# Linear attention block, then a top-2 mixture-of-experts feed-forward layer

A Trainium2 kernel in raw Bass, and a series of changes to it. Each change is traced through the code, then its result is given.

Sixteen images pass through an attention stage whose steps are placed by slot: each engine's program walks `ticks()` and emits a step when `g` reaches that step's slot. The Pool queue then scatters each token's two expert rows from `xf_tok` into `rows_in` with indirect DMAs. The sync queue loads blocks of 256 rows and the matching expert weights into rings of six, and the tensor, scalar and vector engines run up, Gelu and down on them. Finished blocks go to `rows_out`; the Pool queue gathers them into `y_rows`, where they are weighted, added to `x1_tok`, transposed and stored. Semaphores with counts per image, tile or block order all of this, and `claim` guards reuse of the four PSUM banks of `ab`.

## The inputs

The reference program's inputs, by name, type and shape:

~~~text
x: float32 [16, 128, 32, 32]
L0_conv_W_qkv: float32 [384, 128]
L0_conv_W_out: float32 [128, 128]
L0_conv_b_out: float32 [128]
L0_conv_g_norm: float32 [128]
L0_conv_g_out: float32 [128]
L0_ffn_gate_w: float32 [128, 8]
L0_ffn_gate_b: float32 [8]
L0_ffn_W1: float32 [8, 128, 256]
L0_ffn_b1: float32 [8, 256]
L0_ffn_W2: float32 [8, 256, 128]
L0_ffn_b2: float32 [8, 128]
~~~

## The kernel

This version passes the check below. Parts that the changes do not touch are left out, as marked.

~~~python
from contextlib import ExitStack
import concourse.bass as bass
from concourse import mybir
ALU = mybir.AluOpType
ACT = mybir.ActivationFunctionType
X_AXIS = mybir.AxisListType.X
F32 = mybir.dt.float32
BF16 = mybir.dt.bfloat16
I32 = mybir.dt.int32
P = 128
BATCH, CH, TOK = 16, 128, 1024
TILES = TOK // P
HALF = TOK // 2
HT = HALF // P
HEADS, HEAD_DIM = 4, 32
EXPERTS, HIDDEN = 8, 256
KT = HIDDEN // P
LN_C_EPS, LN_T_EPS, RMS_EPS = 1e-6, 1e-5, 1e-12
GROUPS = (2,) * 8
MAX_GROUP = max(GROUPS)
FIRST = tuple(sum(GROUPS[:g]) for g in range(len(GROUPS)))
ROWS = 256
SUB = ROWS // P
BLOCKS = tuple(2 * TOK * size // ROWS + EXPERTS - 1 for size in GROUPS)
BLOCK0 = tuple(sum(BLOCKS[:g]) for g in range(len(GROUPS)))
MAX_BLOCKS, ALL_BLOCKS = max(BLOCKS), sum(BLOCKS)
MOST = MAX_GROUP * TOK // ROWS
CAP = MAX_GROUP * TOK + ROWS
REGION = EXPERTS * CAP + (EXPERTS - 1) * ROWS
WROW = 2 * HIDDEN + KT + CH + 2
B1_COL, B2_COL = 2 * HIDDEN, 2 * HIDDEN + KT
Q_COL, K_COL, V_COL = EXPERTS, EXPERTS + P, EXPERTS + 2 * P
QKV = V_COL + P
WIDE = P + EXPERTS
F_TILES = ((0, 1, 2), (3, 4, 5), (6, 7))
RING = 6
VALUES = 4
OUT_BUFS = 2
X1_RING, XF_RING, BACK_RING, YG_RING, OUT_RING = 8, 2, 3, 16, 4
PERIOD = 42
PACE = tuple((0.6, 0.6, 0.6, 0.8)[n] if n < 4 else 1.0 for n in range(BATCH))
START = tuple(int(4 * sum(PERIOD * PACE[m] for m in range(n))) / 4 for n in range(BATCH))
PE_SLOT = {"X0": 0.5, "X1": 2.25, "Q0": 15, "Q1": 16.25, "Q2": 17, "Q3": 19, "Q4": 20.25, "Q5": 21.5, "Q6": 22.25,
           "Q7": 23, "KT": 27, "KB": 30.75, "C": 37, "T0": 39, "CT": 40.75, "T1": 41.25, "M": 43.75, "F0": 46, "F1": 46.75,
           "F2": 48, "count": 86}
BANK_OF = {"X0": 2, "X1": 3, "Q0": 3, "Q1": 0, "Q2": 1, "Q3": 2, "Q4": 3, "Q5": 0, "Q6": 1, "Q7": 2, "KT": 0, "KB": 1,
           "C": 0, "T0": 1, "T1": 3, "CT": 0, "M": 0, "F0": 0, "F1": 1, "F2": 2, "count": 1, "Y0": 2, "Y1": 3}
ACT_SLOT = {"x_tok0": 1, "x_tok1": 3.75, "qkv": 15.75, "exp_q": 34, "exp_k": 34.25, "q_ch0": 40.75, "ctx_t": 41.75,
            "q_ch1": 42.25, "square0": 46.75, "square1": 48.5, "square2": 49, "exp": 76.5}
DVE_SLOT = {"bn1_0": 4.75, "bn1_1": 5.75, "stats1": 5.75, "inverse": 11.5, "gx": 24.25, "k_part": 24, "q_max": 26.75,
            "q_shift": 28, "k_max": 29, "k_shift": 31.5, "q_sum": 36, "q_norm": 36.75, "ctx": 39.75, "mix": 45.5,
            "norm0": 54, "norm1": 55, "norm2": 56, "x1": 58, "bn2_0": 59.5, "bn2_1": 60.75, "stats2": 62.25,
            "logits": 67, "scores": 72.25, "xf0": 77.75, "xf1": 79.25, "pick": 83, "place": 87.5, "table": 89}
POOL_SLOT = {"r1": 8.25, "rms": 51, "r2": 64.25, "send": 91}
SEND_STEP = FETCH_STEP = 1.25
LOAD_X = -12
UP, DOWN = 5.25, 10.5
XT, GELU, TAKE_Y = 1, 1.5, 1.5
BLOCK_AFTER, FETCH_AFTER, FETCH_PHASE = 3, 13, 28
SCALE, ADD, JOIN = 4, 6, 8.25
def at(n, slot):
    return START[n] + round(4 * PACE[n] * slot) / 4
def group_of(n):
    return max(g for g in range(len(GROUPS)) if FIRST[g] <= n)
def group_of_block(q):
    return max(g for g in range(len(GROUPS)) if BLOCK0[g] <= q)
def start_slot(g):
    last = FIRST[g] + GROUPS[g] - 1
    ready = at(last, POOL_SLOT["send"]) + 2 * TILES * SEND_STEP + BLOCK_AFTER
    return ready if g == 0 else max(ready, start_slot(g - 1) + PERIOD * GROUPS[g - 1])
def block_slot(q):
    g = group_of_block(q)
    return start_slot(g) + int(4 * PERIOD * GROUPS[g] * (q - BLOCK0[g]) / BLOCKS[g]) / 4
def fetch_slot(n):
    g = group_of(n)
    done = start_slot(g) + PERIOD * GROUPS[g] + FETCH_AFTER
    phase = START[BATCH - 1] + FETCH_PHASE
    turn = phase + PERIOD * -((phase - done) // PERIOD)
    if n > FIRST[g]:
        return fetch_slot(n - 1) + PERIOD
    return turn if g == 0 else max(turn, fetch_slot(n - 1) + PERIOD)
BLOCK_SLOT = [block_slot(q) for q in range(ALL_BLOCKS)]
FETCH_SLOT = [[fetch_slot(n) + FETCH_STEP * i for i in range(2 * TILES)] for n in range(BATCH)]
ADD_SLOT = [[FETCH_SLOT[n][2 * HT * (h + 1) - 1] + ADD for h in range(2)] for n in range(BATCH)]
JOIN_SLOT = [[FETCH_SLOT[n][2 * HT * (h + 1) - 1] + JOIN for h in range(2)] for n in range(BATCH)]
END = max(FETCH_SLOT[BATCH - 1]) + 40
def bank_order():
    names = list(PE_SLOT) + ["Y0", "Y1"]
    uses = [(at(n, PE_SLOT[name]), n, names.index(name), name) for n in range(BATCH) for name in PE_SLOT]
    uses += [(JOIN_SLOT[n][h], n, names.index(f"Y{h}"), f"Y{h}") for n in range(BATCH) for h in range(2)]
    return [(n, name) for _, n, _, name in sorted(uses)]
def wait(eng, sem, value):
    if value > 0:
        eng.wait_ge(sem, value)
def uses_before(q, r):
    return (q - r + RING - 1) // RING
def build(nc, x, w_qkv, w_out, b_out, g_norm, g_out, gate_w, gate_b, w1, b1, w2, b2, out):
    x_dram = x.rearrange("b c h w -> (b c) (h w)")
    out_dram = out.rearrange("b c h w -> (b c) (h w)")
    rows_in = [nc.dram_tensor(f"rows_in{i}", [REGION, CH], F32, kind="Internal").ap() for i in range(2)]
    rows_out = [nc.dram_tensor(f"rows_out{i}", [MAX_BLOCKS * ROWS, CH], F32, kind="Internal").ap() for i in range(OUT_BUFS)]
    experts = nc.dram_tensor("experts", [EXPERTS * P, WROW], F32, kind="Internal").ap()
    with ExitStack() as ctx:
        def sb(name, shape, dt=F32):
            return ctx.enter_context(nc.sbuf_tensor(name, shape, dt))
        def sem(name):
            return ctx.enter_context(nc.semaphore(name))
        ab = ctx.enter_context(nc.psum_tensor("ab", [P, 4, HALF], F32))
        h_ps = ctx.enter_context(nc.psum_tensor("h_ps", [P, 2, HALF], F32))
        t_ps = ctx.enter_context(nc.psum_tensor("t_ps", [P, HALF], F32))
        y_ps = ctx.enter_context(nc.psum_tensor("y_ps", [P, HALF], F32))
# ... lines 112 to 153 left out
        qkv = sb("qkv", [P, TILES, QKV + 2])
        gate_x = sb("gate_x", [P, 2, TILES, EXPERTS])
        k_fold = sb("k_fold", [P, 3 * P * TILES // 4])
        q_stat = sb("q_stat", [P, 3, TILES * HEADS])
        k_part = sb("k_part", [P, P])
        k_max = sb("k_max", [P, 1])
        k_diag = sb("k_diag", [P, P])
        k_recip = sb("k_recip", [P, 1])
        ctx_d = sb("ctx_d", [P, P])
        ctx_t = sb("ctx_t", [P, P])
        mix = sb("mix", [P, 2, WIDE])
        q_ch = sb("q_ch", [P, 2, TOK])
        square = sb("square", [P, TILES, CH])
        gate_f = sb("gate_f", [P, TILES, EXPERTS])
        ss = sb("ss", [P, 2, TILES])
        r_rms = sb("r_rms", [P, TILES])
        x1_tok = sb("x1_tok", [P, X1_RING, TILES, CH])
        bn2 = sb("bn2", [P, TILES, 6])
        st2 = sb("st2", [P, 6, TILES])
        r2 = sb("r2", [P, TILES])
        xf_tok = sb("xf_tok", [P, XF_RING, TILES, CH])
        gate = sb("gate", [P, 6, TILES, EXPERTS])
        gate_stat = sb("gate_stat", [P, 6, TILES])
        pick = sb("pick", [P, MAX_GROUP, 2, TILES, EXPERTS])
        picked = sb("picked", [P, TILES + 1, EXPERTS], BF16)
# ... lines 179 to 214 left out
        s_exp_q, s_exp_k = sem("exp_q_done"), sem("exp_k_done")
        s_q_sum, s_q_norm = sem("q_sum_step"), sem("q_normalised")
        s_c_mm, s_ctx = sem("context"), sem("context_step")
        s_ct_mm, s_ctx_t = sem("context_transposed"), sem("context_t_done")
        s_m_mm, s_mix = sem("mix_product"), sem("mix_done")
        s_q_tr, s_q_ch = sem("q_transposed"), sem("q_ch_done")
        s_fin, s_ss = sem("attention_out"), sem("square_sum")
        s_rms, s_y, s_x1 = sem("rms_step"), sem("normed_out"), sem("x1_done")
        s_st2, s_r2, s_xf = sem("stats2_step"), sem("r2_done"), sem("xf_done")
        s_gate, s_gate_exp = sem("gate_step"), sem("gate_exp")
        s_count, s_place, s_plan = sem("rows_counted"), sem("place_step"), sem("plan_step")
        s_back = sem("row_back_done")
        s_sent = [sem(f"rows_sent{i}") for i in range(4)]
        s_zeroed = sem("tail_rows_zeroed")
        s_xb = [sem(f"block_in{r}") for r in range(RING)]
        s_wb = [sem(f"weights_in{r}") for r in range(RING)]
        s_bt, s_xt = sem("block_transposed"), sem("xt_done")
        s_up, s_gelu, s_down = sem("up_done"), sem("gelu_done"), sem("down_done")
        s_yb = sem("block_out_done")
        s_stored = [sem(f"block_stored{r}") for r in range(RING)]
        s_fetched = [sem(f"rows_fetched{r}") for r in range(YG_RING)]
        s_scaled, s_half, s_added = sem("rows_weighted"), sem("first_share_added"), sem("both_shares_added")
        s_join, s_out_sb = sem("out_transposed"), sem("out_half_done")
        s_out = [sem(f"out_stored{r}") for r in range(OUT_RING)]
        ST1, ST2, GATE, PLACE, PLAN = 5, 7, 15, 5, 17
        WREADY = 6
        POOL_CONSTS = 6 + EXPERTS
        READ_OUT = {"X0": (s_x_tok, 2, 1), "X1": (s_x_tok, 2, 2), "KT": (s_k_max, 2, 1), "KB": (s_k_sub, 1, 1),
# ... lines 243 to 255 left out
        def all_stored(eng, blocks):
            for r in range(RING):
                eng.wait_ge(s_stored[r], 16 * uses_before(blocks, r))
        def ticks():
            first = int(at(0, LOAD_X) * 4)
            for tick in range(first, int(END * 4)):
                yield tick / 4
        block = ctx.enter_context(nc.Block())
        @block.sync
        def _(sp):
            def load_x(n):
                wait(sp, s_qkv_mm, (n - 1) * TILES)
                sp.dma_start(x_sb[:, n % 2, :], x_dram[n * P:(n + 1) * P, :]).then_inc(s_x_in[n % 2], 16)
            def values(at, count, top):
                _, got = nc.values_load_multi_w_load_instructions(
                    at, engines=[mybir.EngineType.SP], min_val=0, max_val=top,
                    skip_runtime_bounds_check_because="rows and experts are counted on the chip and clamped there")
                return got
            def zero_tails(p):
                sp.wait_ge(s_plan, PLAN * (p + 1))
                wait(sp, s_bt, BLOCK0[p - 1] if p > 0 else 0)
                first = 2 * MAX_BLOCKS
                for row in values(plan[0:1, p % 2, first:first + EXPERTS], EXPERTS, EXPERTS * CAP - ROWS):
                    sp.dma_start(rows_in[p % 2][bass.ds(row, ROWS), :].rearrange("(p s) c -> p (s c)", s=SUB),
                                 zeros[:, :]).then_inc(s_zeroed, 16)
            def load_block(q, rows):
                p = group_of_block(q)
                j, r = q - BLOCK0[p], q % RING
                if j == 0:
                    for n in range(FIRST[p], FIRST[p] + GROUPS[p]):
                        sp.wait_ge(s_sent[n % 4], 256 * (n // 4 + 1))
                    sp.wait_ge(s_zeroed, 16 * EXPERTS * (p + 1))
                if q == 0:
                    sp.wait_ge(s_experts, 16 * 5)
                    sp.wait_ge(s_spare, 16 * 2 * (EXPERTS - 1))
                if j % VALUES == 0:
                    some = min(VALUES, BLOCKS[p] - j)
                    rows[0] = values(plan[0:1, p % 2, j:j + some], some, REGION - ROWS)
                    rows[1] = values(plan[0:1, p % 2, MAX_BLOCKS + j:MAX_BLOCKS + j + some], some, (EXPERTS - 1) * P)
                wait(sp, s_bt, q - RING + 1)
                sp.dma_start(xb[:, r, :, :].rearrange("p s c -> p (s c)"),
                             rows_in[p % 2][bass.ds(rows[0][j % VALUES], ROWS), :].rearrange("(p s) c -> p (s c)", s=SUB)
                             ).then_inc(s_xb[r], 16)
                wait(sp, s_yb, q - RING + 1)
                sp.dma_start(wb[:, r, 0:B2_COL + CH],
                             experts[bass.ds(rows[1][j % VALUES], P), 0:B2_COL + CH]).then_inc(s_wb[r], 16)
            def store_block(q):
                p = group_of_block(q)
                j, r = q - BLOCK0[p], q % RING
                if j == 0 and p >= OUT_BUFS:
                    wait(sp, s_added, 2 * FIRST[p - OUT_BUFS + 1])
                sp.wait_ge(s_yb, q + 1)
                sp.dma_start(rows_out[p % OUT_BUFS][j * ROWS:(j + 1) * ROWS, :].rearrange("(p s) c -> p (s c)", s=SUB),
                             yb[:, r, :, :].rearrange("p s c -> p (s c)")).then_inc(s_stored[r], 16)
            def store_out(n, h):
                half = 2 * n + h
                sp.wait_ge(s_out_sb, half + 1)
                sp.dma_start(out_dram[n * P:(n + 1) * P, h * HALF:(h + 1) * HALF],
                             out_sb[:, half % OUT_RING, :]).then_inc(s_out[half % OUT_RING], 16)
            def load_experts():
                for k in range(KT):
                    sp.dma_start(wide[:, :, HIDDEN + k * CH:HIDDEN + (k + 1) * CH],
                                 w2[:, k * P:(k + 1) * P, :]).then_inc(s_experts, 16)
                sp.dma_start(wide[:, :, 0:HIDDEN], w1).then_inc(s_experts, 16)
                sp.dma_start(wide[:, :, B2_COL:B2_COL + CH],
                             b2.unsqueeze(1).broadcast_to((EXPERTS, P, CH))).then_inc(s_experts, 16)
                sp.wait_ge(s_wready, WREADY)
                sp.dma_start(wide[:, :, B1_COL:B2_COL].rearrange("e p k -> p e k"),
                             b1_t[:, :].rearrange("p (e k) -> p e k", k=KT)).then_inc(s_experts, 16)
                sp.wait_ge(s_const, POOL_CONSTS)
                for i in range(2):
                    for j in range(EXPERTS - 1):
                        spare = rows_in[i][EXPERTS * CAP + j * ROWS:EXPERTS * CAP + (j + 1) * ROWS, :]
                        sp.dma_start(spare.rearrange("(p s) c -> p (s c)", s=SUB), zeros[:, :]).then_inc(s_spare, 16)
            wide = experts.rearrange("(e p) w -> e p w", p=P)
            load_x(0)
            sp.dma_start(wqkv_raw[:, :, :], w_qkv.rearrange("(j o) c -> o j c", j=3)).then_inc(s_load_qkv, 16)
            sp.dma_start(g_norm_bc[:, :], g_norm.partition_broadcast(P)).then_inc(s_load_qkv, 16)
            load_x(1)
            load_experts()
# ... lines 336 to 352 left out
            for r in range(OUT_RING):
                sp.wait_ge(s_out[r], 16 * (2 * BATCH // OUT_RING))
        @block.gpsimd
        def _(pool):
# ... lines 357 to 361 left out
            pool.memset(zeros[:, :], 0.0).then_inc(s_const, 1)
            pool.memset(qkv[:, :, QKV:QKV + 2], 1.0).then_inc(s_const, 1)
            for e in range(EXPERTS):
                pool.memset(rank[:, e:e + 1], float(EXPERTS - e)).then_inc(s_const, 1)
# ... lines 366 to 377 left out
            def power(n, g):
                if g == at(n, POOL_SLOT["r1"]):
                    wait(pool, s_qkv, n * TILES)
                    pool.wait_ge(s_st1, n * ST1 + ST1)
                    pool.tensor_tensor(r1[:, :], st1[:, 4, :], minus_half[:, :], ALU.pow).then_inc(s_r1, 1)
                if g == at(n, POOL_SLOT["rms"]):
                    wait(pool, s_y, n * 3)
                    pool.wait_ge(s_ss, (n + 1) * TILES)
                    pool.tensor_tensor(ss[:, 1, :], ss[:, 0, :], rms_eps[:, :], ALU.add).then_inc(s_rms, 1)
                    pool.wait_ge(s_rms, n * 2 + 1)
                    pool.tensor_tensor(r_rms[:, :], ss[:, 1, :], minus_half[:, :], ALU.pow).then_inc(s_rms, 1)
                if g == at(n, POOL_SLOT["r2"]):
                    wait(pool, s_xf, n * 2)
                    pool.wait_ge(s_st2, n * ST2 + ST2)
                    pool.tensor_tensor(r2[:, :], st2[:, 3, :], minus_half[:, :], ALU.pow).then_inc(s_r2, 1)
            def send(n, i):
                t, k = i // 2, i % 2
                if i == 0:
                    pool.wait_ge(s_xf, n * 2 + 2)
                    pool.wait_ge(s_place, PLACE * (n + 1))
                    g = group_of(n)
                    wait(pool, s_bt, BLOCK0[g - 1] if g > 0 else 0)
                pool.indirect_dma_start(
                    out=rows_in[group_of(n) % 2],
                    out_offset=bass.IndirectOffsetOnAxis(ap=row_of[:, n % X1_RING, k, t:t + 1], axis=0),
                    in_=xf_tok[:, n % XF_RING, t, :], in_offset=None).then_inc(s_sent[n % 4], 16)
            def fetch(n, i):
                t, k, p = i // 2, i % 2, group_of(n)
                r = (n * TILES + t) % YG_RING
                if i == 0:
                    pool.wait_ge(s_back, p + 1)
                    all_stored(pool, BLOCK0[p] + BLOCKS[p])
                if k == 0 and t % HT == 0:
                    wait(pool, s_added, n * 2 + t // HT + 1 - YG_RING // HT)
                pool.indirect_dma_start(
                    out=y_rows[:, r, k, :], out_offset=None, in_=rows_out[p % OUT_BUFS][0:BLOCKS[p] * ROWS, :],
                    in_offset=bass.IndirectOffsetOnAxis(
                        ap=row_back[:, p % BACK_RING, n - FIRST[p], k, t:t + 1], axis=0)
                ).then_inc(s_fetched[r], 16)
            pool.wait_ge(s_const, POOL_CONSTS)
            for g in ticks():
                for n in range(BATCH):
                    power(n, g)
                    for i in range(2 * TILES):
                        if g == at(n, POOL_SLOT["send"]) + SEND_STEP * i:
                            send(n, i)
                        if g == FETCH_SLOT[n][i]:
                            fetch(n, i)
        @block.scalar
        def _(act):
            act.dma_start(w_out_raw[:, :], w_out).then_inc(s_load_small, 16)
            act.dma_start(g_out_bc[:, :], g_out.partition_broadcast(P)).then_inc(s_load_small, 16)
            act.dma_start(b_out_bc[:, 0:P], b_out.partition_broadcast(P)).then_inc(s_load_small, 16)
            act.dma_start(gate_b_bc[:, :], gate_b.partition_broadcast(P)).then_inc(s_load_small, 16)
            act.dma_start(gate_w_sb[:, :], gate_w).then_inc(s_load_small, 16)
            act.dma_start(g_out_col[:, :], g_out.unsqueeze(1)).then_inc(s_load_small, 16)
            act.dma_start(b_out_col[:, :], b_out.unsqueeze(1)).then_inc(s_load_small, 16)
            act.dma_start(b1_raw[:, :], b1.rearrange("e (k p) -> (e k) p", p=P)).then_inc(s_load_small, 16)
            def attention(n, g):
                for h in [h for h in range(2) if g == at(n, ACT_SLOT[f"x_tok{h}"])]:
# ... lines 438 to 440 left out
                    act.activation(x_tok[:, n % 2, h * HT:(h + 1) * HT, :].rearrange("p t c -> p (t c)"),
                                   ab[:, BANK_OF[f"X{h}"], :], ACT.Copy).then_inc(s_x_tok, 1)
                for t in [t for t in range(TILES) if g == at(n, ACT_SLOT["qkv"] + 1.1 * t)]:
                    if t == 0:
# ... lines 445 to 450 left out
                    act.activation(qkv[:, t, 0:QKV], ab[:, BANK_OF[f"Q{t}"], 0:QKV], ACT.Copy,
                                   scale=r1[:, t:t + 1]).then_inc(s_qkv, 1)
                if g == at(n, ACT_SLOT["exp_q"]):
                    act.wait_ge(s_q_sub, n + 1)
# ... lines 455 to 461 left out
                    take_q(n, 0)
                if g == at(n, ACT_SLOT["ctx_t"]):
                    act.wait_ge(s_ct_mm, n + 1)
                    wait(act, s_m_mm, n)
                    act.activation(ctx_t[:, :], ab[:, BANK_OF["CT"], 0:P], ACT.Copy).then_inc(s_ctx_t, 1)
                if g == at(n, ACT_SLOT["q_ch1"]):
                    take_q(n, 1)
                for h in [h for h in range(3) if g == at(n, ACT_SLOT[f"square{h}"])]:
                    if h == 0:
                        wait(act, s_rms, n * 2)
                    act.wait_ge(s_fin, n * 3 + h + 1)
                    for k, t in enumerate(F_TILES[h]):
                        act.activation(square[:, t, :], ab[:, BANK_OF[f"F{h}"], k * WIDE:k * WIDE + P], ACT.Square,
                                       accum_out=ss[:, 0, t:t + 1]).then_inc(s_ss, 1)
                if g == at(n, ACT_SLOT["exp"]):
                    act.wait_ge(s_gate, n * GATE + 2)
                    act.activation(gate[:, 2, :, :], gate[:, 1, :, :], ACT.Exp).then_inc(s_gate_exp, 1)
            def take_q(n, h):
                act.wait_ge(s_q_tr, n * 2 + h + 1)
                if h == 0:
                    wait(act, s_fin, (n - 1) * 3)
                act.activation(q_ch[:, n % 2, h * HALF:(h + 1) * HALF], ab[:, BANK_OF[f"T{h}"], :],
                               ACT.Copy).then_inc(s_q_ch, 1)
            def weigh(n, t):
                k = n * TILES + t
                r = k % YG_RING
                act.wait_ge(s_fetched[r], 32 * (k // YG_RING + 1))
                for i in range(2):
                    act.activation(y_rows[:, r, i, :], y_rows[:, r, i, :], ACT.Copy,
                                   scale=share[:, n % X1_RING, i, t:t + 1]).then_inc(s_scaled, 1)
            def take_xt(q):
                act.wait_ge(s_bt, q + 1)
                wait(act, s_up, q - 1)
                act.activation(xt[:, q % 2, :], t_ps[:, 0:ROWS], ACT.Copy).then_inc(s_xt, 1)
            def gelu(q, k):
                act.wait_ge(s_up, q + 1)
                if k == 0:
                    wait(act, s_down, q - 1)
                act.activation(hid[:, q % 2, k, :], h_ps[:, q % 2, k * ROWS:(k + 1) * ROWS], ACT.Gelu,
                               bias=wb[:, q % RING, B1_COL + k:B1_COL + k + 1]).then_inc(s_gelu, 1)
            def take_out(n, h):
                half = 2 * n + h
                r = half % OUT_RING
                act.wait_ge(s_join, half + 1)
                wait(act, s_out[r], 16 * (half // OUT_RING))
                act.activation(out_sb[:, r, :], ab[:, BANK_OF[f"Y{h}"], :], ACT.Copy).then_inc(s_out_sb, 1)
            for g in ticks():
                for n in range(BATCH):
# ... lines 510 to 524 left out
        def _(dve):
            def then(ins, sem, value):
                ins.then_inc(sem, 1)
                dve.wait_ge(sem, value)
            for i in range(HEADS):
                rows = slice(i * HEAD_DIM, (i + 1) * HEAD_DIM)
                for j in range(HEADS):
                    dve.memset(head_mask[rows, j * HEAD_DIM:(j + 1) * HEAD_DIM],
                               float(HEAD_DIM) ** -0.5 if i == j else 0.0).then_inc(s_index, 1)
            dve.memset(picked[:, TILES, :], 0.0).then_inc(s_index, 1)
            consts = 4 + HEADS * HEADS + 1
# ... lines 536 to 547 left out
            dve.wait_ge(s_load_small, 16 * 8)
            dve.tensor_scalar(g_out_bc[:, :], g_out_bc[:, :], float(CH) ** 0.5, None, ALU.mult).then_inc(s_wready, 1)
            dve.tensor_scalar(b_out_bc[:, 0:P], b_out_bc[:, 0:P], 1.0 / HEADS, None, ALU.mult).then_inc(s_wready, 1)
            dve.tensor_scalar(b_out_rows[:, :], ones[:, :], b_out_col[:, 0:1], None, ALU.mult).then_inc(s_fold, 1)
            dve.wait_ge(s_wtr, 2)
            dve.tensor_copy(w_out_t[:, 0:P], h_ps[:, 1, 0:P]).then_inc(s_wready, 1)
            dve.tensor_copy(b1_t[:, :], h_ps[:, 1, P:P + EXPERTS * KT]).then_inc(s_wready, 1)
            then(dve.scalar_tensor_tensor(out=gate_c[:, :], in0=h_ps[:, 1, 2 * P:WIDE + P], scalar=-1.0 / CH,
                                          in1=gate_w_sb[:, :], op0=ALU.mult, op1=ALU.add), s_fold, 2)
# ... lines 557 to 559 left out
            dve.wait_ge(s_wtr, 3)
            dve.tensor_copy(w_out_t[:, P:WIDE], h_ps[:, 1, 0:EXPERTS]).then_inc(s_wready, 1)
            dve.tensor_scalar(b_out_bc[:, P:WIDE], h_ps[:, 1, P:WIDE], 1.0 / HEADS, None, ALU.mult).then_inc(s_wready, 1)
            dve.wait_ge(s_index, consts)
            dve.tensor_copy(region[:, :], region_i[:, :]).then_inc(s_index, 1)
            dve.tensor_copy(full[:, :], full_i[:, :]).then_inc(s_index, 1)
            dve.tensor_scalar(upto[:, :, :], upto_i[:, :, :], 0.0, None, ALU.is_ge).then_inc(s_index, 1)
            dve.tensor_copy(block_no[:, :], block_i[:, :]).then_inc(s_index, 1)
            dve.tensor_scalar(block_row[:, :], block_i[:, :], float(ROWS), None, ALU.mult).then_inc(s_index, 1)
            dve.wait_ge(s_index, consts + 5)
            dve.wait_ge(s_wready, WREADY)
            def per_head(k):
                return q_stat[:, k, :].rearrange("p (t h) -> p t h", h=HEADS)
            def over_dims(k):
                return per_head(k).unsqueeze(3).broadcast_to((P, TILES, HEADS, HEAD_DIM))
            q_heads = qkv[:, :, Q_COL:K_COL].rearrange("p t (h d) -> p t h d", d=HEAD_DIM)
            def attention(n, g):
# ... lines 577 to 587 left out
                if g == at(n, DVE_SLOT["inverse"]):
                    dve.wait_ge(s_r1, n + 1)
                    dve.tensor_tensor(inverse[:, :], st1[:, 4, :], r1[:, :], ALU.mult).then_inc(s_inverse, 1)
                if g == at(n, DVE_SLOT["gx"]):
                    dve.wait_ge(s_qkv, (n + 1) * TILES)
# ... lines 593 to 595 left out
                if g == at(n, DVE_SLOT["k_part"]):
# ... lines 597 to 602 left out
                    wait(dve, s_kt_mm, n)
                    dve.tensor_tensor(k_part[:, :], two[:, 0:P], two[:, P:2 * P], ALU.max).then_inc(s_k_part, 1)
                if g == at(n, DVE_SLOT["q_max"]):
                    dve.tensor_reduce(per_head(0), q_heads, X_AXIS, ALU.max).then_inc(s_q_max, 1)
# ... lines 607 to 609 left out
                if g == at(n, DVE_SLOT["k_max"]):
                    dve.wait_ge(s_kt_mm, n + 1)
                    then(dve.tensor_reduce(k_max[:, :], ab[:, BANK_OF["KT"], 0:P], X_AXIS, ALU.max), s_k_max, n * 2 + 1)
                    wait(dve, s_kb_mm, n)
                    dve.tensor_scalar(k_diag[:, :], ident[:, :], k_max[:, 0:1], None, ALU.mult).then_inc(s_k_max, 1)
                if g == at(n, DVE_SLOT["k_shift"]):
                    dve.wait_ge(s_kb_mm, n + 1)
# ... lines 617 to 655 left out
                if g == at(n, DVE_SLOT["x1"]):
                    dve.wait_ge(s_y, n * 3 + 3)
                    dve.tensor_tensor(x1, x_tok[:, n % 2, :, :], x1, ALU.add).then_inc(s_x1, 1)
                for h in [h for h in range(2) if g == at(n, DVE_SLOT[f"bn2_{h}"])]:
                    if h == 0:
# ... lines 661 to 673 left out
                    dve.wait_ge(s_r2, n + 1)
                    then(dve.tensor_tensor(gate_f[:, :, :], gate_f[:, :, :], over_experts(r2[:, :]), ALU.mult),
                         s_logits, n * 3 + 2)
                    wait(dve, s_gate, n * GATE)
                    dve.tensor_tensor(logits, gate_f[:, :, :], gate_b_bc[:, :].unsqueeze(1).broadcast_to(
                        (P, TILES, EXPERTS)), ALU.add).then_inc(s_logits, 1)
                if g == at(n, DVE_SLOT["scores"]):
                    scores(n)
                for h in [h for h in range(2) if g == at(n, DVE_SLOT[f"xf{h}"])]:
                    if h == 0:
                        dve.wait_ge(s_r2, n + 1)
                        if n >= XF_RING:
                            dve.wait_ge(s_sent[(n - XF_RING) % 4], 256 * ((n - XF_RING) // 4 + 1))
                    for t in range(h * HT, (h + 1) * HT):
                        last = dve.tensor_scalar(xf_tok[:, n % XF_RING, t, :], x1[:, t, :], st2[:, 5, t:t + 1],
                                                 r2[:, t:t + 1], ALU.subtract, ALU.mult)
                    last.then_inc(s_xf, 1)
                if g == at(n, DVE_SLOT["pick"]):
                    choose(n)
                if g == at(n, DVE_SLOT["place"]):
                    find_rows(n)
                if g == at(n, DVE_SLOT["table"]) and n + 1 in FIRST + (BATCH,):
                    make_plan(group_of(n))
            def stats1(base):
                mean_e, m2_e, mean_o, m2_o = (bn1[:, :, k] for k in (1, 2, 4, 5))
                dve.tensor_tensor(st1[:, 0, :], mean_e, mean_o, ALU.subtract)
                then(dve.tensor_tensor(st1[:, 1, :], m2_e, m2_o, ALU.add), s_st1, base + 2)
                dve.tensor_scalar(st1[:, 3, :], st1[:, 1, :], 1.0 / CH, RMS_EPS * LN_C_EPS / CH, ALU.mult, ALU.add)
                then(dve.scalar_tensor_tensor(out=st1[:, 2, :], in0=st1[:, 0, :], scalar=0.25, in1=st1[:, 0, :],
                                              op0=ALU.mult, op1=ALU.mult), s_st1, base + 3)
                then(dve.tensor_tensor(st1[:, 2, :], st1[:, 2, :], st1[:, 3, :], ALU.add), s_st1, base + 4)
                dve.tensor_scalar(st1[:, 4, :], st1[:, 2, :], 1.0 + RMS_EPS / CH, None, ALU.mult).then_inc(s_st1, 1)
            def stats2(base):
                mean_e, m2_e, mean_o, m2_o = (bn2[:, :, k] for k in (1, 2, 4, 5))
                then(dve.tensor_tensor(st2[:, 0, :], mean_e, mean_o, ALU.subtract), s_st2, base + 2)
                then(dve.tensor_tensor(st2[:, 4, :], mean_e, mean_o, ALU.add), s_st2, base + 3)
                then(dve.tensor_tensor(st2[:, 1, :], m2_e, m2_o, ALU.add), s_st2, base + 4)
                dve.tensor_scalar(st2[:, 5, :], st2[:, 4, :], 0.5, None, ALU.mult)
                dve.tensor_scalar(st2[:, 1, :], st2[:, 1, :], 1.0 / CH, LN_T_EPS, ALU.mult, ALU.add).then_inc(s_st2, 1)
                then(dve.scalar_tensor_tensor(out=st2[:, 2, :], in0=st2[:, 0, :], scalar=0.25, in1=st2[:, 0, :],
                                              op0=ALU.mult, op1=ALU.mult), s_st2, base + 6)
                dve.tensor_tensor(st2[:, 3, :], st2[:, 1, :], st2[:, 2, :], ALU.add).then_inc(s_st2, 1)
# ... lines 716 to 718 left out
            def over_experts(stat):
                return stat.unsqueeze(2).broadcast_to((P, TILES, EXPERTS))
            def scores(n):
                dve.wait_ge(s_logits, n * 3 + 3)
                base, first_of = n * GATE, pick[:, n - FIRST[group_of(n)], 0, :, :]
                then(dve.tensor_reduce(top, logits, X_AXIS, ALU.max), s_gate, base + 1)
                wait(dve, s_gate_exp, n)
                then(dve.tensor_tensor(below, logits, over_experts(top), ALU.subtract), s_gate, base + 2)
                then(dve.scalar_tensor_tensor(out=work, in0=below, scalar=0.0, in1=ranks, op0=ALU.is_equal,
                                              op1=ALU.mult), s_gate, base + 3)
                then(dve.tensor_reduce(best, work, X_AXIS, ALU.max), s_gate, base + 4)
                then(dve.tensor_tensor(first_of, work, over_experts(best), ALU.is_equal), s_gate, base + 5)
# ... lines 731 to 761 left out
            def make_plan(p):
# ... lines 763 to 801 left out
                dve.wait_ge(s_plan, base + PLAN)
                wait(dve, s_added, FIRST[p - BACK_RING + 1] * 2 if p >= BACK_RING else 0)
                dve.tensor_tensor(row_back[:, p % BACK_RING, 0:size, :, :].rearrange("p i k t -> p (i k t)"),
                                  moved_by[:, 0:size, :, :].rearrange("p i k t -> p (i k t)"),
                                  row_f[:, 0:size, :, :].rearrange("p i k t -> p (i k t)"), ALU.add).then_inc(s_back, 1)
            def take_y(q):
                dve.wait_ge(s_down, q + 1)
                wait(dve, s_stored[q % RING], 16 * (q // RING))
                dve.tensor_tensor(yb[:, q % RING, :, :], y_ps[:, 0:ROWS].rearrange("p (s c) -> p s c", c=CH),
                                  wb[:, q % RING, B2_COL:B2_COL + CH].unsqueeze(1).broadcast_to((P, SUB, CH)),
                                  ALU.add).then_inc(s_yb, 1)
            def add_rows(n, h):
                half = 2 * n + h
                r = half * HT % YG_RING
                acc = x1_tok[:, n % X1_RING, h * HT:(h + 1) * HT, :]
                dve.wait_ge(s_scaled, (half + 1) * 2 * HT)
                then(dve.tensor_tensor(acc, acc, y_rows[:, r:r + HT, 0, :], ALU.add), s_half, half + 1)
                dve.tensor_tensor(acc, acc, y_rows[:, r:r + HT, 1, :], ALU.add).then_inc(s_added, 1)
# ... lines 820 to 830 left out
        def _(pe):
            def claim(n, name):
                s, count = last_read[n, name]
                if s is not None:
                    wait(pe, s, count)
                return ab[:, BANK_OF[name], :]
            def turn(n, name, src, done):
                bank = claim(n, name)
                for k in range(HT):
                    last = pe.transpose(bank[:, k * P:(k + 1) * P], src(k), ident[:, :])
                last.then_inc(done, 1)
            def attention(n, g):
# ... lines 843 to 848 left out
                for t in [t for t in range(TILES) if g == at(n, PE_SLOT[f"Q{t}"])]:
                    if t == 0:
                        pe.wait_ge(s_wqkv, 8)
                    pe.matmul(claim(n, f"Q{t}")[:, 0:QKV], x_sb[:, n % 2, t * P:(t + 1) * P], wqkv_t[:, :], start=True,
                              stop=True).then_inc(s_qkv_mm, 1)
                if g == at(n, PE_SLOT["KT"]):
                    pe.wait_ge(s_k_part, n * 3 + 3)
                    pe.transpose(claim(n, "KT")[:, 0:P], k_part[:, :], ident[:, :]).then_inc(s_kt_mm, 1)
                if g == at(n, PE_SLOT["KB"]):
                    pe.wait_ge(s_k_max, n * 2 + 2)
                    pe.matmul(claim(n, "KB")[:, 0:P], ones[:, :], k_diag[:, :], start=True, stop=True).then_inc(s_kb_mm, 1)
                if g == at(n, PE_SLOT["C"]):
                    pe.wait_ge(s_exp_k, n + 1)
# ... lines 862 to 869 left out
                if g == at(n, PE_SLOT["CT"]):
                    pe.wait_ge(s_ctx, n * 2 + 2)
                    pe.transpose(claim(n, "CT")[:, 0:P], ctx_d[:, :], ident[:, :]).then_inc(s_ct_mm, 1)
                if g == at(n, PE_SLOT["T1"]):
                    turn(n, "T1", lambda k: qkv[:, HT + k, Q_COL:K_COL], s_q_tr)
                if g == at(n, PE_SLOT["M"]):
                    pe.wait_ge(s_ctx_t, n + 1)
                    pe.wait_ge(s_wready, WREADY)
                    pe.matmul(claim(n, "M")[:, 0:WIDE], ctx_t[:, :], w_out_t[:, :], start=True,
                              stop=True).then_inc(s_m_mm, 1)
                for h in [h for h in range(3) if g == at(n, PE_SLOT[f"F{h}"])]:
                    if h == 0:
# ... lines 882 to 902 left out
            def turn_block(q):
                r = q % RING
                pe.wait_ge(s_xb[r], 16 * (q // RING + 1))
                wait(pe, s_xt, q)
                for i in range(SUB):
                    last = pe.transpose(t_ps[:, i * P:(i + 1) * P], xb[:, r, i, :], ident[:, :])
                last.then_inc(s_bt, 1)
            def up(q):
                r = q % RING
                pe.wait_ge(s_wb[r], 16 * (q // RING + 1))
                pe.wait_ge(s_xt, q + 1)
                wait(pe, s_gelu, (q - 1) * KT)
                for k in range(KT):
                    last = pe.matmul(h_ps[:, q % 2, k * ROWS:(k + 1) * ROWS], wb[:, r, k * P:(k + 1) * P],
                                     xt[:, q % 2, :], start=True, stop=True)
                last.then_inc(s_up, 1)
            def down(q):
                r = q % RING
                pe.wait_ge(s_gelu, (q + 1) * KT)
                wait(pe, s_yb, q)
                for i in range(SUB):
                    for k in range(KT):
                        last = pe.matmul(y_ps[:, i * P:(i + 1) * P], hid[:, q % 2, k, i * P:(i + 1) * P],
                                         wb[:, r, HIDDEN + k * CH:HIDDEN + (k + 1) * CH], start=k == 0,
                                         stop=k == KT - 1)
                last.then_inc(s_down, 1)
            def join(n, h):
                pe.wait_ge(s_added, n * 2 + h + 1)
                turn(n, f"Y{h}", lambda k: x1_tok[:, n % X1_RING, h * HT + k, :], s_join)
# ... lines 932 to 962 left out
_INS = ['x', 'L0_conv_W_qkv', 'L0_conv_W_out', 'L0_conv_b_out', 'L0_conv_g_norm', 'L0_conv_g_out',
        'L0_ffn_gate_w', 'L0_ffn_gate_b', 'L0_ffn_W1', 'L0_ffn_b1', 'L0_ffn_W2', 'L0_ffn_b2']
_OUTS = [((16, 128, 32, 32), 'float32')]
def kernel(**inputs):
# ... lines 967 to 972 left out
    for name in _INS:
        a = _np.ascontiguousarray(inputs[name])
        arrays[f"in_{name}_dram"] = a
        args.append(nc.dram_tensor(f"in_{name}_dram", a.shape, _mybir.dt.from_np(a.dtype), kind="ExternalInput").ap())
    for i, (shape, dtype) in enumerate(_OUTS):
        dt = _mybir.dt.from_np(_np.dtype(dtype))
        args.append(nc.dram_tensor(f"out_{i}_dram", shape, dt, kind="ExternalOutput").ap())
# ... lines 980 to 984 left out
~~~

## The check

Each version is built for the chip and then run in the instruction-level simulator with its race detector on. The run must end, and the outputs must be finite and agree with the reference within bounds. A version can fail by a data race (a PSUM bank conflict among them), a semaphore race, a deadlock, NaN or inf, wrong values, a read of memory that it has not written, or a refusal by the build. The simulator fills memory that was never written with NaN and refuses most reads of bytes that still belong to an earlier tile.

## Change 1, to the kernel above

This one passes the check and is taken as given; a later change starts from it.

~~~diff
--- before.py
+++ after.py
@@ -40,24 +40,24 @@
 PERIOD = 42
 PACE = tuple((0.6, 0.6, 0.6, 0.8)[n] if n < 4 else 1.0 for n in range(BATCH))
 START = tuple(int(4 * sum(PERIOD * PACE[m] for m in range(n))) / 4 for n in range(BATCH))
-PE_SLOT = {"X0": 0.5, "X1": 2.25, "Q0": 15, "Q1": 16.25, "Q2": 17, "Q3": 19, "Q4": 20.25, "Q5": 21.5, "Q6": 22.25,
-           "Q7": 23, "KT": 27, "KB": 30.75, "C": 37, "T0": 39, "CT": 40.75, "T1": 41.25, "M": 43.75, "F0": 46, "F1": 46.75,
+PE_SLOT = {"X0": 0, "X1": 1.75, "Q0": 15, "Q1": 16.1, "Q2": 17.2, "Q3": 18.3, "Q4": 19.4, "Q5": 20.5, "Q6": 21.6,
+           "Q7": 22.7, "KT": 27, "KB": 30.75, "C": 38, "T0": 40, "CT": 41, "T1": 41.5, "M": 43, "F0": 46, "F1": 47,
            "F2": 48, "count": 86}
 BANK_OF = {"X0": 2, "X1": 3, "Q0": 3, "Q1": 0, "Q2": 1, "Q3": 2, "Q4": 3, "Q5": 0, "Q6": 1, "Q7": 2, "KT": 0, "KB": 1,
            "C": 0, "T0": 1, "T1": 3, "CT": 0, "M": 0, "F0": 0, "F1": 1, "F2": 2, "count": 1, "Y0": 2, "Y1": 3}
-ACT_SLOT = {"x_tok0": 1, "x_tok1": 3.75, "qkv": 15.75, "exp_q": 34, "exp_k": 34.25, "q_ch0": 40.75, "ctx_t": 41.75,
-            "q_ch1": 42.25, "square0": 46.75, "square1": 48.5, "square2": 49, "exp": 76.5}
-DVE_SLOT = {"bn1_0": 4.75, "bn1_1": 5.75, "stats1": 5.75, "inverse": 11.5, "gx": 24.25, "k_part": 24, "q_max": 26.75,
-            "q_shift": 28, "k_max": 29, "k_shift": 31.5, "q_sum": 36, "q_norm": 36.75, "ctx": 39.75, "mix": 45.5,
-            "norm0": 54, "norm1": 55, "norm2": 56, "x1": 58, "bn2_0": 59.5, "bn2_1": 60.75, "stats2": 62.25,
-            "logits": 67, "scores": 72.25, "xf0": 77.75, "xf1": 79.25, "pick": 83, "place": 87.5, "table": 89}
-POOL_SLOT = {"r1": 8.25, "rms": 51, "r2": 64.25, "send": 91}
+ACT_SLOT = {"x_tok0": 1.5, "x_tok1": 3.25, "qkv": 15.75, "exp_q": 34, "exp_k": 34.25, "q_ch0": 41, "ctx_t": 42,
+            "q_ch1": 42.5, "square0": 47, "square1": 48, "square2": 49, "exp": 76.5}
+DVE_SLOT = {"bn1_0": 3, "bn1_1": 5, "stats1": 7, "inverse": 11.5, "gx": 24.5, "k_part": 25.25, "q_max": 26.75,
+            "q_shift": 28, "k_max": 29.5, "k_shift": 31.5, "q_sum": 36, "q_norm": 37.75, "ctx": 40.25, "mix": 44.5,
+            "norm0": 54, "norm1": 55, "norm2": 56, "x1": 58, "bn2_0": 59.5, "bn2_1": 60.75, "stats2": 62,
+            "logits": 66.75, "scores": 72.25, "xf0": 78, "xf1": 79.25, "pick": 83, "place": 87.5, "table": 89}
+POOL_SLOT = {"r1": 9, "rms": 51, "r2": 64, "send": 91}
 SEND_STEP = FETCH_STEP = 1.25
 LOAD_X = -12
-UP, DOWN = 5.25, 10.5
-XT, GELU, TAKE_Y = 1, 1.5, 1.5
-BLOCK_AFTER, FETCH_AFTER, FETCH_PHASE = 3, 13, 28
-SCALE, ADD, JOIN = 4, 6, 8.25
+UP, DOWN = 5, 10.5
+XT, GELU, TAKE_Y = 1, 1.5, 1.75
+BLOCK_AFTER, FETCH_AFTER, FETCH_PHASE = 3, 14, 28
+SCALE, ADD, JOIN = 4, 6, 7.5
 def at(n, slot):
     return START[n] + round(4 * PACE[n] * slot) / 4
 def group_of(n):
@@ -224,7 +224,7 @@
         s_gate, s_gate_exp = sem("gate_step"), sem("gate_exp")
         s_count, s_place, s_plan = sem("rows_counted"), sem("place_step"), sem("plan_step")
         s_back = sem("row_back_done")
-        s_sent = [sem(f"rows_sent{i}") for i in range(4)]
+        s_sent = [sem(f"rows_sent{i}") for i in range(2 * TILES)]
         s_zeroed = sem("tail_rows_zeroed")
         s_xb = [sem(f"block_in{r}") for r in range(RING)]
         s_wb = [sem(f"weights_in{r}") for r in range(RING)]
~~~

## Change 2, to the kernel above

~~~diff
--- before.py
+++ after.py
@@ -36,6 +36,7 @@
 RING = 6
 VALUES = 4
 OUT_BUFS = 2
+MOVING = 3
 X1_RING, XF_RING, BACK_RING, YG_RING, OUT_RING = 8, 2, 3, 16, 4
 PERIOD = 42
 PACE = tuple((0.6, 0.6, 0.6, 0.8)[n] if n < 4 else 1.0 for n in range(BATCH))
@@ -224,7 +225,7 @@
         s_gate, s_gate_exp = sem("gate_step"), sem("gate_exp")
         s_count, s_place, s_plan = sem("rows_counted"), sem("place_step"), sem("plan_step")
         s_back = sem("row_back_done")
-        s_sent = [sem(f"rows_sent{i}") for i in range(4)]
+        s_sent = [sem(f"rows_sent{i}") for i in range(2 * TILES)]
         s_zeroed = sem("tail_rows_zeroed")
         s_xb = [sem(f"block_in{r}") for r in range(RING)]
         s_wb = [sem(f"weights_in{r}") for r in range(RING)]
@@ -283,7 +284,8 @@
                 j, r = q - BLOCK0[p], q % RING
                 if j == 0:
                     for n in range(FIRST[p], FIRST[p] + GROUPS[p]):
-                        sp.wait_ge(s_sent[n % 4], 256 * (n // 4 + 1))
+                        for t in range(TILES):
+                            sp.wait_ge(s_sent[n % 2 * TILES + t], 32 * (n // 2 + 1))
                     sp.wait_ge(s_zeroed, 16 * EXPERTS * (p + 1))
                 if q == 0:
                     sp.wait_ge(s_experts, 16 * 5)
@@ -400,7 +402,7 @@
                 pool.indirect_dma_start(
                     out=rows_in[group_of(n) % 2],
                     out_offset=bass.IndirectOffsetOnAxis(ap=row_of[:, n % X1_RING, k, t:t + 1], axis=0),
-                    in_=xf_tok[:, n % XF_RING, t, :], in_offset=None).then_inc(s_sent[n % 4], 16)
+                    in_=xf_tok[:, n % XF_RING, t, :], in_offset=None).then_inc(s_sent[n % 2 * TILES + t], 16)
             def fetch(n, i):
                 t, k, p = i // 2, i % 2, group_of(n)
                 r = (n * TILES + t) % YG_RING
@@ -414,14 +416,31 @@
                     in_offset=bass.IndirectOffsetOnAxis(
                         ap=row_back[:, p % BACK_RING, n - FIRST[p], k, t:t + 1], axis=0)
                 ).then_inc(s_fetched[r], 16)
+            def room(turn):
+                if turn < MOVING:
+                    return
+                _, n, t, back = moves[turn - MOVING]
+                if back:
+                    k = n * TILES + t
+                    pool.wait_ge(s_fetched[k % YG_RING], 32 * (k // YG_RING + 1))
+                else:
+                    pool.wait_ge(s_sent[n % 2 * TILES + t], 32 * (n // 2 + 1))
+            moves = sorted([(at(n, POOL_SLOT["send"]) + SEND_STEP * (2 * t + 1), n, t, False)
+                            for n in range(BATCH) for t in range(TILES)] +
+                           [(FETCH_SLOT[n][2 * t + 1], n, t, True) for n in range(BATCH) for t in range(TILES)])
+            turn_of = {(n, t, back): k for k, (_, n, t, back) in enumerate(moves)}
             pool.wait_ge(s_const, POOL_CONSTS)
             for g in ticks():
                 for n in range(BATCH):
                     power(n, g)
                     for i in range(2 * TILES):
                         if g == at(n, POOL_SLOT["send"]) + SEND_STEP * i:
+                            if i % 2 == 0:
+                                room(turn_of[n, i // 2, False])
                             send(n, i)
                         if g == FETCH_SLOT[n][i]:
+                            if i % 2 == 0:
+                                room(turn_of[n, i // 2, True])
                             fetch(n, i)
         @block.scalar
         def _(act):
@@ -683,7 +702,8 @@
                     if h == 0:
                         dve.wait_ge(s_r2, n + 1)
                         if n >= XF_RING:
-                            dve.wait_ge(s_sent[(n - XF_RING) % 4], 256 * ((n - XF_RING) // 4 + 1))
+                            for t in range(TILES):
+                                dve.wait_ge(s_sent[(n - XF_RING) % 2 * TILES + t], 32 * ((n - XF_RING) // 2 + 1))
                     for t in range(h * HT, (h + 1) * HT):
                         last = dve.tensor_scalar(xf_tok[:, n % XF_RING, t, :], x1[:, t, :], st2[:, 5, t:t + 1],
                                                  r2[:, t:t + 1], ALU.subtract, ALU.mult)
~~~

The change keeps one `s_sent` semaphore per image parity and token tile, and makes the Pool queue wait through `room` for the move `MOVING` turns earlier. Two things are to be checked: whether both DMAs of `moves[turn - MOVING]` are already issued when `room` waits, and whether every threshold `32 * (n // 2 + 1)` on `s_sent` is reached only once both sends of that tile have landed.

A tile's two DMAs stand 1.25 slots apart, and `room` is called only before the even one. `moves` is sorted by the odd DMA's slot. One image's sends span 18.75 slots and consecutive images' sends start at least 25 apart; fetches of consecutive images start at least 42 apart. Within either stream, odd slots therefore lie at least 2.5 apart. Any four neighbouring entries include two of one stream, so the first entry's odd DMA precedes the last entry's even DMA by at least 1.25. Both awaited DMAs are already issued, and the DMA page says DMA engines wait on no semaphore, so no cycle arises.

Each `s_sent[n % 2 * TILES + t]` gains 2 × 16 = 32 per image of its parity. `send(n + 2, 0)` awaits `s_xf`, and DVE writes that image's `xf_tok` only after awaiting all eight of image n's semaphores. Thus 32 * (n // 2 + 1) is exactly the sum through both sends of image n. `s_fetched` also gains 32 per tile; reuse awaits `s_added`, which follows `weigh`'s wait on it.

Verdict: it passes the check.

Result: the version passed the check.

## Change 3, to the kernel above

~~~diff
--- before.py
+++ after.py
@@ -36,6 +36,7 @@
 RING = 6
 VALUES = 4
 OUT_BUFS = 2
+MOVING = 3
 X1_RING, XF_RING, BACK_RING, YG_RING, OUT_RING = 8, 2, 3, 16, 4
 PERIOD = 42
 PACE = tuple((0.6, 0.6, 0.6, 0.8)[n] if n < 4 else 1.0 for n in range(BATCH))
@@ -401,6 +402,12 @@
                     out=rows_in[group_of(n) % 2],
                     out_offset=bass.IndirectOffsetOnAxis(ap=row_of[:, n % X1_RING, k, t:t + 1], axis=0),
                     in_=xf_tok[:, n % XF_RING, t, :], in_offset=None).then_inc(s_sent[n % 4], 16)
+            def landed(n, i, back):
+                if back:
+                    r = (n * TILES + i // 2) % YG_RING
+                    pool.wait_ge(s_fetched[r], 16 * ((n * TILES + i // 2) // YG_RING * 2 + i % 2 + 1))
+                else:
+                    pool.wait_ge(s_sent[n % 4], 16 * (n // 4 * 2 * TILES + i + 1))
             def fetch(n, i):
                 t, k, p = i // 2, i % 2, group_of(n)
                 r = (n * TILES + t) % YG_RING
@@ -415,13 +422,24 @@
                         ap=row_back[:, p % BACK_RING, n - FIRST[p], k, t:t + 1], axis=0)
                 ).then_inc(s_fetched[r], 16)
             pool.wait_ge(s_const, POOL_CONSTS)
+            moves = sorted([(at(n, POOL_SLOT["send"]) + SEND_STEP * i, n, i, False) for n in range(BATCH)
+                            for i in range(2 * TILES)] +
+                           [(FETCH_SLOT[n][i], n, i, True) for n in range(BATCH) for i in range(2 * TILES)],
+                           key=lambda m: m[:3])
+            turn = {(n, i, back): k for k, (_, n, i, back) in enumerate(moves)}
+            def room(n, i, back):
+                k = turn[n, i, back] - MOVING
+                if k >= 0:
+                    landed(*moves[k][1:])
             for g in ticks():
                 for n in range(BATCH):
                     power(n, g)
                     for i in range(2 * TILES):
                         if g == at(n, POOL_SLOT["send"]) + SEND_STEP * i:
+                            room(n, i, False)
                             send(n, i)
                         if g == FETCH_SLOT[n][i]:
+                            room(n, i, True)
                             fetch(n, i)
         @block.scalar
         def _(act):
~~~

The change makes the Pool queue wait, before each row DMA, until the DMA issued `MOVING` places earlier has landed. Two things are to be checked: whether the order of `moves` equals the order in which `send` and `fetch` are issued, and whether the counts that `landed` awaits on `s_sent[n % 4]` and `s_fetched[r]` identify one DMA's completion while later DMAs on the same semaphore are in flight.

The loop walks `g`, then `n`, then `i`. `moves` is sorted with `key=lambda m: m[:3]`, which is slot, image, index. An image's fetches come after its group's sends, so a send and a fetch never share all three. List order therefore equals issue order, and `turn[n, i, back] - MOVING` names the DMA issued three places earlier.

Every send of image 0 adds 16 to `s_sent[0]`. Sends 0, 1 and 2 are issued with no wait on any of them. Before send 3, `room` computes k = 0 and `landed` awaits 16 * (0 + 0 + 1) = 16, while the three DMAs together add 48. The DMA page states that each DMA's engines post their +1 separately and that two DMAs in flight on one semaphore fill each other's count. The value 16 can come from send 1 or 2 while send 0 is still moving, so this wait has several possible satisfiers.

`s_fetched[r]` has the same fault at even `i`, but later. `load_block` and the `xf` step await multiples of 256, so a chip would merely issue row DMAs early; the race rule is broken.

Verdict: it fails with a semaphore race.

Result: the version failed with a semaphore race.

~~~text
SemaphoreRace: Pool (I-4132) waits for semaphore $156 rows_sent0 >= 16, which can be met by Pool (I-4115) (incremented it to 16) and also by Pool (I-4129) (incremented it to 48): on hardware the wait may pass after either.
~~~

## Change 4, on top of change 2

~~~diff
--- before.py
+++ after.py
@@ -36,7 +36,7 @@
 RING = 6
 VALUES = 4
 OUT_BUFS = 2
-MOVING = 3
+MOVING = 2
 X1_RING, XF_RING, BACK_RING, YG_RING, OUT_RING = 8, 2, 3, 16, 4
 PERIOD = 42
 PACE = tuple((0.6, 0.6, 0.6, 0.8)[n] if n < 4 else 1.0 for n in range(BATCH))
@@ -402,7 +402,7 @@
                 pool.indirect_dma_start(
                     out=rows_in[group_of(n) % 2],
                     out_offset=bass.IndirectOffsetOnAxis(ap=row_of[:, n % X1_RING, k, t:t + 1], axis=0),
-                    in_=xf_tok[:, n % XF_RING, t, :], in_offset=None).then_inc(s_sent[n % 2 * TILES + t], 16)
+                    in_=xf_tok[:, n % XF_RING, t, :], in_offset=None).then_inc(s_sent[n % 4], 16)
             def fetch(n, i):
                 t, k, p = i // 2, i % 2, group_of(n)
                 r = (n * TILES + t) % YG_RING
~~~

The change lowers `MOVING` from 3 to 2 and makes `send` increment `s_sent[n % 4]`, leaving the waits on `s_sent` as they are. Two things are to be checked: whether both DMAs of `moves[turn - MOVING]` precede the wait in `room` on the Pool queue, and whether `send` raises every semaphore that `room`, `load_block` and the `xf` step await to its threshold.

`room` runs before a tile's even DMA, and `moves` is ordered by the odd one. Sends of successive tiles lie at least 2.5 slots apart, and so do fetches. Any three neighbouring entries include two of one stream, so the first entry's odd DMA stands at least 1.25 slots before the last entry's even one. With `MOVING = 2` both awaited DMAs are already issued.

`send` now adds 16 to `s_sent[n % 4]`, so all 16 sends of image 0 raise `s_sent[0]`. Its tiles 0 and 1 go out with no wait in `room`: four DMAs, 64 in total. Before tile 2, `room` awaits `s_sent[0]` >= 32 for tile 0. By the DMA page, DMAs in flight on one semaphore fill each other's count, so tile 1's sends can supply part of that 32 while tile 0's are unfinished. The wait does not identify tile 0.

A second fault follows: before tile 3, `room` awaits `s_sent[1]` >= 32, which only images 1, 5, 9 and 13 raise, all behind this wait on Pool. The ambiguous wait stands one tile earlier in Pool's stream and is met first.

Verdict: it fails with a semaphore race.

Result: the version failed with a semaphore race.

~~~text
SemaphoreRace: Pool (I-4247) waits for semaphore $156 rows_sent0 >= 32, which can be met by Pool (I-4227) (incremented it to 16), Pool (I-4238) (incremented it to 32) and also by Pool (I-4241) (incremented it to 48), Pool (I-4244) (incremented it to 64): on hardware the wait may pass after either.
~~~

## Change 5, on top of change 1

~~~diff
--- before.py
+++ after.py
@@ -38,8 +38,8 @@
 OUT_BUFS = 2
 X1_RING, XF_RING, BACK_RING, YG_RING, OUT_RING = 8, 2, 3, 16, 4
 PERIOD = 42
-PACE = tuple((0.6, 0.6, 0.6, 0.8)[n] if n < 4 else 1.0 for n in range(BATCH))
-START = tuple(int(4 * sum(PERIOD * PACE[m] for m in range(n))) / 4 for n in range(BATCH))
+START = tuple(PERIOD * n for n in range(BATCH))
+PACE = (1.0,) * BATCH
 PE_SLOT = {"X0": 0, "X1": 1.75, "Q0": 15, "Q1": 16.1, "Q2": 17.2, "Q3": 18.3, "Q4": 19.4, "Q5": 20.5, "Q6": 21.6,
            "Q7": 22.7, "KT": 27, "KB": 30.75, "C": 38, "T0": 40, "CT": 41, "T1": 41.5, "M": 43, "F0": 46, "F1": 47,
            "F2": 48, "count": 86}
@@ -163,7 +163,7 @@
         ctx_t = sb("ctx_t", [P, P])
         mix = sb("mix", [P, 2, WIDE])
         q_ch = sb("q_ch", [P, 2, TOK])
-        square = sb("square", [P, TILES, CH])
+        square = sb("square", [P, CH])
         gate_f = sb("gate_f", [P, TILES, EXPERTS])
         ss = sb("ss", [P, 2, TILES])
         r_rms = sb("r_rms", [P, TILES])
@@ -224,7 +224,7 @@
         s_gate, s_gate_exp = sem("gate_step"), sem("gate_exp")
         s_count, s_place, s_plan = sem("rows_counted"), sem("place_step"), sem("plan_step")
         s_back = sem("row_back_done")
-        s_sent = [sem(f"rows_sent{i}") for i in range(2 * TILES)]
+        s_sent = [sem(f"rows_sent{i}") for i in range(4)]
         s_zeroed = sem("tail_rows_zeroed")
         s_xb = [sem(f"block_in{r}") for r in range(RING)]
         s_wb = [sem(f"weights_in{r}") for r in range(RING)]
@@ -471,7 +471,7 @@
                         wait(act, s_rms, n * 2)
                     act.wait_ge(s_fin, n * 3 + h + 1)
                     for k, t in enumerate(F_TILES[h]):
-                        act.activation(square[:, t, :], ab[:, BANK_OF[f"F{h}"], k * WIDE:k * WIDE + P], ACT.Square,
+                        act.activation(square[:, :], ab[:, BANK_OF[f"F{h}"], k * WIDE:k * WIDE + P], ACT.Square,
                                        accum_out=ss[:, 0, t:t + 1]).then_inc(s_ss, 1)
                 if g == at(n, ACT_SLOT["exp"]):
                     act.wait_ge(s_gate, n * GATE + 2)
~~~

The change spaces all images evenly at `PERIOD`, shrinks `square` to one tile that every Square activation writes, and returns `s_sent` to 4 semaphores. Two things are to be checked: whether successive activations may overwrite `square` with no wait between them and no reader of its contents, and whether the engine streams that the new `START` and `PACE` produce keep every semaphore wait satisfiable.

`F_TILES[0]` is (0, 1, 2), so after one wait on `s_fin` ACT issues three Square activations. In the version it starts from they write `square[:, t, :]`, separate slices. Here each writes `square[:, :]`, the same 128 floats per partition. Each raises `s_ss`, but the printed wait on `s_ss` is Pool's; ACT runs from t = 0 to t = 1 without one. The wait on `s_fin` orders ACT behind PE, and for image 0 `wait(act, s_rms, n * 2)` has value 0 and emits nothing.

A strict FIFO queue fixes start order, yet the ScalarE page reports that back-to-back ACTIVATEs overlap by about 93 ns. No completion of t = 0's write is awaited before t = 1 writes the same bytes, so image 0's first two Squares conflict. The sums go to separate columns `ss[:, 0, t:t + 1]`, so on a chip the overlap could mix only the squares; the detector's rule is broken.

The second place does not decide: `n % 4` stays within four semaphores, each image adds 16 × 16 = 256, and no `s_sent` threshold depends on `START` or `PACE`. `bank_order` does sort by the new slots, but the conflict above stands whatever that order is.

Verdict: it fails with a data race.

Result: the version failed with a data race.

~~~text
RaceCondition: Single-core race (core 0)
WRITE(square) without proper synchronization with prior op WRITE(square) which is Activation instruction #26, but this WRITE is only synchronized with Activation instructions through #23.
Prior Instruction I-6040 : ACT Activation wait:S[attention_out]>=1 out=[dt.float32@square_set:[[128, 128], [1, 128]], dt.float32@ss_set:[[16, 128], [1, 1]]] in=[dt.float32@ab_set:[[2048, 128], [1, 128]], 0, 1, 0] func=ActivationFunctionType.Square  update:S[square_sum]++1
Current Instruction I-6041 : ACT Activation out=[dt.float32@square_set:[[128, 128], [1, 128]], dt.float32@ss_set+1:[[16, 128], [1, 1]]] in=[dt.float32@ab_set+136:[[2048, 128], [1, 128]], 0, 1, 0] func=ActivationFunctionType.Square  update:S[square_sum]++1
~~~
